# A change to a kernel

A Trainium2 kernel in raw Bass. Each change is traced through the code before it is run; then its result is given, and at the end why.

## The inputs

From the reference program:

~~~python
kernel_name = 'mk_decoder_postln_d1_seqx_r4_4f60dd'
~~~

The reference program's inputs, by name, type and shape:

~~~text
x: float32 [4, 512, 256]
ctx_1024: float32 [4, 512, 256]
L0_attn_q_w: float32 [256, 256]
L0_attn_k_w: float32 [256, 256]
L0_attn_v_w: float32 [256, 256]
L0_attn_b_w: float32 [4, 256]
L0_attn_convq_w: float32 [256, 4]
L0_attn_convk_w: float32 [256, 4]
L0_attn_convv_w: float32 [256, 4]
L0_attn_fir_s: float32 [4, 64, 3]
L0_attn_fir_l: float32 [4, 64, 31]
L0_attn_fir_wd: float32 [4, 64, 64]
L0_attn_g1_w: float32 [512, 316]
L0_attn_g1_b: float32 [512]
L0_attn_g2_w: float32 [20, 512]
L0_attn_g2_b: float32 [20]
L0_attn_value_bias: float32 [4]
L0_attn_log_temp: float32 [4]
L0_attn_floor_logit: float32 [4]
L0_attn_onorm_w: float32 [64]
L0_attn_o_w: float32 [256, 256]
L0_xattn_Wq: float32 [256, 256]
L0_xattn_bq: float32 [256]
L0_xattn_Wk: float32 [256, 256]
L0_xattn_bk: float32 [256]
L0_xattn_Wv: float32 [256, 256]
L0_xattn_bv: float32 [256]
L0_xattn_Wo: float32 [256, 256]
L0_xattn_bo: float32 [256]
L0_ffn_w_gate: int32 [768, 256]
L0_ffn_w_up: int32 [768, 256]
L0_ffn_w_down: int32 [256, 768]
~~~

## The kernel

This version passes the check below. Parts that the changes do not touch are left out, as marked.

~~~python
from contextlib import ExitStack
import numpy as np
import concourse.bass as bass
from concourse import mybir
F32 = mybir.dt.float32
I32 = mybir.dt.int32
ALU = mybir.AluOpType
ACT = mybir.ActivationFunctionType
AX = mybir.AxisListType
P = 128
B, L, D = 4, 512, 256
H, DK = 4, 64
KT = D // P
TT = L // P
BT = B * TT
NJ = L // DK
CONV_K, FIR_S, FIR_L, FIR_W = 4, 3, 31, 64
LEVELS = 7
GH = 2 * D
NG = 5
HID = 768
MF = HID // P
# ... lines 23 to 30 left out
def shape_constants():
# ... lines 32 to 64 left out
    row = np.zeros((P, P)); row[0, 0] = L
    c["dc_row"] = row
    return {n: np.ascontiguousarray(a.astype(np.float32).reshape(P, -1)) for n, a in c.items()}
LATE_CONST = ("dft", "idft")
class Signal:
    def __init__(self, sem, per_round, base=0):
# ... lines 71 to 76 stand in the diff
        n = int(np.prod(shape))
        v = arena[:, at:at + n]
        if len(shape) == 2:
            v = v.rearrange("p (a b) -> p a b", a=shape[0])
        elif len(shape) == 3:
            v = v.rearrange("p (a b c) -> p a b c", a=shape[0], b=shape[1])
        elif len(shape) == 4:
            v = v.rearrange("p (a b c d) -> p a b c d", a=shape[0], b=shape[1], c=shape[2])
        out[name] = v
        at += n
    assert at <= arena.shape[1], (at, arena.shape)
    return out
def over_last(ap, n):
# ... lines 90 to 96 stand in the diff
        v.bn_stats(buf["ln"][:, t, :], x[:, t, :]).then_inc(sig["ln_st"].sem, 1)
    dve.wait_ge(sig["ln_st"].sem, sig["ln_st"].at(b, TT))
    v.memset(scratch, 0.0)
    for t in range(TT):
# ... lines 101 to 117 stand in the diff
        short = sb("short", [P, BT, D])
        delta = sb("delta", [P, BT, D])
        arena = sb("arena", [P, 29600])
        v_tiles = v_win[:, :, :].rearrange("p (t two) c -> p t two c", two=2)
        const_shapes = {n: a.shape[1] for n, a in shape_constants().items() if n not in LATE_CONST}
        const = {n: sb("c_" + n, [P, w]) for n, w in const_shapes.items()}
        ident = const["ident"]
        levels = const["levels"][:, :].rearrange("p (k c) -> p k c", k=LEVELS - 1)
        late = carve(v_win[:, :, :].rearrange("p t c -> p (t c)"), {
# ... lines 127 to 134 left out
        g1x_w = sb("g1x_w", [P, KT, GH])
        g1s_w = sb("g1s_w", [P, GH])
        g1_bias = sb("g1_bias", [P, GH // P])
        g2_w = sb("g2_w", [P, GH // P, NG * H])
        onorm = sb("onorm", [P, 1])
# ... lines 140 to 143 left out
        g2_bias = sb("g2_bias", [P, NG * H])
# ... lines 145 to 148 left out
        keep = sb("keep", [P, H])
        half_exp = sb("half_exp", [P, 2, 16])
# ... lines 151 to 154 left out
        scratch = sb("scratch", [P, 1])[:]
# ... lines 156 to 165 left out
        with nc.Block() as block:
            @block.sync
            def _(sp):
# ... lines 169 to 171 left out
                    sp.dma_start(A1["xT"], dr["xT"][b].rearrange("(k p) t -> p k t", p=P)).then_inc(s1["xT_in"].sem, 16)
# ... lines 173 to 202 left out
            def _(pe):
                def project(b):
                    pe.wait_ge(s1["xT_in"].sem, s1["xT_in"].at(b, 16))
                    for m in range(KT):
                        for k in range(KT):
                            i = nc.tensor.matmul(bank[m][:], qkv_w[:, k, (m + 4) * P:(m + 5) * P], A1["xT"][:, k, :],
                                                 start=(k == 0), stop=(k == KT - 1))
                        i.then_inc(s1["proj"].sem, 1)
# ... lines 211 to 238 left out
            def _(act):
# ... lines 240 to 261 left out
            def _(dve):
# ... lines 263 to 295 left out
            def _(pool):
# ... lines 297 to 329 left out
        with nc.Block() as block:
            @block.sync
            def _(sp):
# ... lines 333 to 335 left out
                    sp.dma_start(A2["xT"], dr["xT"][b].rearrange("(k p) t -> p k t", p=P)).then_inc(s2["xT_in"].sem, 16)
# ... lines 337 to 357 left out
            def _(pe):
                mm = nc.tensor.matmul
                def project(b, m):
                    if m == 0:
                        pe.wait_ge(s2["xT_in"].sem, s2["xT_in"].at(b, 16))
                    if m >= 2:
                        pe.wait_ge(s2["conv"].sem, s2["conv"].at(b, 3 * (m - 1)))
                    for k in range(KT):
                        i = mm(bank[m % 2][:], qkv_w[:, k, m * P:(m + 1) * P], A2["xT"][:, k, :],
                               start=(k == 0), stop=(k == KT - 1))
                    i.then_inc(s2["proj"].sem, 1)
# ... lines 369 to 403 left out
                        i = nc.tensor.transpose(turn_bank(TT + n)[:, h * P:(h + 1) * P], A2["X"][:, t, h, :], ident[:])
# ... lines 405 to 528 left out
            def _(act):
# ... lines 530 to 584 left out
            def _(dve):
# ... lines 586 to 593 left out
                def round_(b, more):
# ... lines 595 to 597 left out
                    flat = A2["k_tok"].rearrange("p t c -> p (t c)")
# ... lines 599 to 622 left out
                        v.tensor_tensor(A2["X"][:, t, :, :], A2["AL"][:, t, :, :], over_tiles(const["level0"][:], H),
                                        ALU.mult).then_inc(s2["x_first"].sem, 1)
                        dve.wait_ge(s2["x_first"].sem, s2["x_first"].at(b, 2 * t + 1))
                        v.tensor_tensor(A2["X"][:, t, :, :], A2["X"][:, t, :, :], over_tiles(ident[:], H),
                                        ALU.add).then_inc(s2["x_first"].sem, 1)
# ... lines 628 to 665 left out
                round_(B - 1, False)
            @block.gpsimd
            def _(pool):
                g = nc.gpsimd
                with pool.Fori(0, B) as b:
                    pool.wait_ge(s2["ss_eps"].sem, s2["ss_eps"].at(b, 2))
                    g.tensor_tensor(A2["rn"].rearrange("p a t h -> p (a t h)"), A2["ss"],
                                    half_exp[:, :, :].rearrange("p a n -> p (a n)"), ALU.pow).then_inc(s2["norms"].sem, 1)
                    pool.wait_ge(s2["norms"].sem, s2["norms"].at(b, 1))
# ... lines 675 to 692 stand in the diff
            elif n == 3:
                src = v_tiles[:, bass.ds(b * TT, TT), 1, :]
# ... lines 695 to 714 stand in the diff
                for n in ("xq_w", "xkv_w", "xo_w"):
                    sp.dma_start(late[n], dr[n + "T"].rearrange("(k p) n -> p k n", p=P)).then_inc(late_loaded.sem, 16)
# ... lines 717 to 912 stand in the diff
            "t3": (2, XH), "t4": (2, XH), "Es": (HALF,), "co": (L + 2,), "m8": (8,), "mr": (8,), "nb": (1,),
            "rep": (L + 2,), "ex": (L,), "e6": (TOPK,), "s6": (1,), "r6": (1,), "aeo": (L,), "AT": (4, XH),
            "AF": (3, 2, XH), "OF": (4, D), "Eb": (KT, HALF), "oT": (KT, L), "x1b": (TT, D), "xr": (TT, D),
            "ln": (TT, 6), "mv": (TT, 2), "ve": (TT,), "rs": (TT,)})
        free_4 = ("af", "at4_out", "ceo", "cf_mm", "co_out", "es_out", "ot_out", "res4", "x2_out")
        s4 = signals(4, {
# ... lines 919 to 921 left out
            "of_v": 2, "of_g": 2, "of": 2, "ot_mm": 2, "eb_out": 2, "ot_out": 4, "y4_mm": 2, "x1b_out": 1, "res4": 2,
            "ln_st": 9, "ln_rs": 1, "x2_out": 4, "sentinels": 0}, free_4)
        ab = lambda i: A4["PR"][:, i, :, :]
        with nc.Block() as block:
            @block.sync
            def _(sp):
# ... lines 928 to 931 left out
                    sp.dma_start(A4["ctx"], dr["ctx"][b].rearrange("(t p) d -> p t d", p=P)).then_inc(s4["ctx_in"].sem, 16)
            @block.tensor
            def _(pe):
                mm = nc.tensor.matmul
# ... lines 936 to 962 left out
                    pe.wait_ge(s4["res4"].sem, s4["res4"].at(b, 0))
# ... lines 964 to 1005 left out
            def _(act):
# ... lines 1007 to 1037 left out
            def _(dve):
                v = nc.vector
                dve.wait_ge(s4["sentinels"].sem, 2)
                with dve.Fori(0, B) as b:
                    x1 = delta[:, bass.ds(b * TT, TT), :]
                    dve.wait_ge(s4["x2_out"].sem, s4["x2_out"].at(b, 0))
# ... lines 1044 to 1094 left out
                    a1, a2, a3 = (A4["AF"][:, n, :, :] for n in range(3))
# ... lines 1096 to 1107 left out
                    v.tensor_tensor(A4["OF"][:, 0::2, :], ab(0), ab(1), ALU.subtract).then_inc(s4["of"].sem, 1)
                    v.tensor_tensor(A4["OF"][:, 1::2, :], ab(2), ab(3), ALU.add).then_inc(s4["of"].sem, 1)
                    for m in range(KT):
                        dve.wait_ge(s4["eb_out"].sem, s4["eb_out"].at(b, m + 1))
                        eb, od = A4["Eb"][:, m, :], bank[5 + m][:, HALF:L]
                        v.tensor_tensor(A4["oT"][:, m, 0:HALF], eb, od, ALU.add).then_inc(s4["ot_out"].sem, 1)
                        v.tensor_tensor(A4["oT"][:, m, HALF:L], eb, od, ALU.subtract).then_inc(s4["ot_out"].sem, 1)
                    dve.wait_ge(s4["x1b_out"].sem, s4["x1b_out"].at(b, 1))
                    for i2 in range(2):
                        dve.wait_ge(s4["y4_mm"].sem, s4["y4_mm"].at(b, i2 + 1))
# ... lines 1118 to 1124 stand in the diff
                g.memset(A4["co"][:, L:L + 2], -BIG).then_inc(s4["sentinels"].sem, 1)
                g.memset(A4["mr"], -BIG).then_inc(s4["sentinels"].sem, 1)
                with pool.Fori(0, B) as b:
                    c = A4["ctx"]
                    pool.wait_ge(s4["ctx_in"].sem, s4["ctx_in"].at(b, 16))
                    pool.wait_ge(s4["cf_mm"].sem, s4["cf_mm"].at(b, 0))
                    g.tensor_tensor(A4["ceo"][:, 0, :, :], c[:, 0:2, :], c[:, 2:4, :], ALU.add).then_inc(s4["ceo"].sem, 1)
                    g.tensor_tensor(A4["ceo"][:, 1, :, :], c[:, 0:2, :], c[:, 2:4, :], ALU.subtract).then_inc(s4["ceo"].sem, 1)
                    pool.wait_ge(s4["res4"].sem, s4["res4"].at(b, 0))
# ... lines 1134 to 1144 left out
                    pool.wait_ge(s4["ln_st"].sem, s4["ln_st"].at(b, 9))
                    g.tensor_tensor(A4["rs"], A4["ve"], half_exp[:, 0, 0:TT], ALU.pow).then_inc(s4["ln_rs"].sem, 1)
        A5 = carve(arena, {"wi": (3, KT * HID), "wg": (KT, HID), "wu": (KT, HID), "wd": (MF, D),
# ... lines 1148 to 1150 left out
        s5 = signals(5, {"w_in": 0, "w_f32": 0, "x2_copy": 1, "x_turned5": 2, "x2T_out": 2, "gate_mm": 6, "up_mm": 6,
                      "gate_silu": 6, "h_out": 6, "y5_mm": 2, "res5": 2, "ln_st": 9, "ln_rs": 1, "y_out": 4,
                      "stored": 16}, free_5)
        with nc.Block() as block:
            @block.sync
            def _(sp):
# ... lines 1157 to 1163 left out
                    sp.wait_ge(s5["y_out"].sem, s5["y_out"].at(b, 4))
# ... lines 1165 to 1167 left out
            def _(pe):
                mm = nc.tensor.matmul
# ... lines 1170 to 1185 left out
                    pe.wait_ge(s5["res5"].sem, s5["res5"].at(b, 0))
# ... lines 1187 to 1193 left out
            def _(act):
# ... lines 1195 to 1199 left out
                with act.Fori(0, B) as b:
# ... lines 1201 to 1203 left out
                    for m in range(MF):
                        act.wait_ge(s5["gate_mm"].sem, s5["gate_mm"].at(b, m + 1))
                        act.wait_ge(s5["h_out"].sem, s5["h_out"].at(b, m - 1 if m >= 2 else 0))
                        nc.scalar.activation(A5["sg"][:, m % 2, :], bank[2 + m % 2][:], ACT.Silu)\
                            .then_inc(s5["gate_silu"].sem, 1)
            @block.vector
            def _(dve):
                v = nc.vector
                with dve.Fori(0, B) as b:
                    for m in range(MF):
                        dve.wait_ge(s5["gate_silu"].sem, s5["gate_silu"].at(b, m + 1))
                        dve.wait_ge(s5["up_mm"].sem, s5["up_mm"].at(b, m + 1))
                        v.tensor_tensor(A5["hT"][:, m, :], A5["sg"][:, m % 2, :], bank[4 + m % 2][:], ALU.mult)\
                            .then_inc(s5["h_out"].sem, 1)
                    for i2 in range(2):
                        dve.wait_ge(s5["y5_mm"].sem, s5["y5_mm"].at(b, i2 + 1))
# ... lines 1220 to 1226 stand in the diff
                    pool.wait_ge(s5["res5"].sem, s5["res5"].at(b, 0))
                    nc.gpsimd.tensor_copy(A5["x2"], short[:, bass.ds(b * TT, TT), :]).then_inc(s5["x2_copy"].sem, 1)
                    pool.wait_ge(s5["ln_st"].sem, s5["ln_st"].at(b, 9))
                    nc.gpsimd.tensor_tensor(A5["rs"], A5["ve"], half_exp[:, 0, 0:TT], ALU.pow).then_inc(s5["ln_rs"].sem, 1)
def kernel(**inputs):
    import concourse.bacc as _bacc
    from concourse.bass_utils import run_bass_kernel_spmd as _run
    def turned(name):
        return np.ascontiguousarray(np.asarray(inputs[name]).T)
# ... lines 1236 to 1264 left out
    dr = {n: nc.dram_tensor("in_" + n, v.shape, mybir.dt.from_np(v.dtype), kind="ExternalInput").ap()
# ... lines 1266 to 1270 left out
~~~

## The check

Each version is built for the chip and then run in the instruction-level simulator with its race detector on. The run must end, and the outputs must be finite and agree with the reference within bounds. A version can fail by a data race, a semaphore race, a deadlock, NaN or inf, wrong values, a read of memory that it has not written, or a refusal by the build. The simulator fills memory that was never written with NaN and refuses most reads of bytes that still belong to an earlier tile. The race detector takes semaphore waits and drains, with what follows from them, as order. Queue order serves between TensorE's matmuls and transposes, except in the row-tile case below; on another engine it does not order a compute instruction's write after an earlier compute instruction's read, whatever the distance. It also counts as data races, when nothing orders them, two engines on one PSUM bank and 32-partition quadrant, reads included; two matmuls from different row tiles of one tiling mode into one bank and quadrant; and two Pool instructions in which different Q7 cores both read or both write the same 16 partitions, the cores being counted from each operand's start partition. A wait on an engine's compute instruction covers its earlier compute instructions. Most reads of SBUF or PSUM bytes last written under another tensor's name are refused, padding included.

## Change 1, to the kernel above

~~~diff
--- before.py
+++ after.py
@@ -71,6 +71,8 @@
         self.sem, self.n, self.base = sem, per_round, base
     def at(self, rnd, k):
         return rnd * self.n + (self.base + k)
+    def two_before(self, rnd):
+        return rnd * self.n + (self.base - self.n)
 def carve(arena, sizes, at=0):
     out = {}
     for name, shape in sizes.items():
@@ -90,7 +92,7 @@
     return ap.unsqueeze(len(ap.shape)).broadcast_to(list(ap.shape) + [n])
 def over_tiles(ap, n):
     return ap.unsqueeze(1).broadcast_to([ap.shape[0], n] + list(ap.shape[1:]))
-def layer_norm(dve, scratch, b, x, buf, sig, summed, dst, done):
+def norm_statistics(dve, scratch, b, x, buf, sig, summed):
     v = dve
     for t in range(TT):
         dve.wait_ge(sig[summed].sem, sig[summed].at(b, t // 2 + 1))
@@ -101,17 +103,18 @@
         v.bn_aggr(buf["mv"][:, t, :], buf["ln"][:, t, :]).then_inc(sig["ln_st"].sem, 1)
     dve.wait_ge(sig["ln_st"].sem, sig["ln_st"].at(b, 2 * TT))
     v.tensor_scalar(buf["ve"], buf["mv"][:, :, 1], 1e-5, None, ALU.add).then_inc(sig["ln_st"].sem, 1)
+def norm_apply(dve, b, x, buf, sig, dst, done):
     dve.wait_ge(sig["ln_rs"].sem, sig["ln_rs"].at(b, 1))
     for t in range(TT):
-        v.tensor_scalar(dst(t), x[:, t, :], buf["mv"][:, t, 0:1], buf["rs"][:, t:t + 1], ALU.subtract,
-                        ALU.mult).then_inc(sig[done].sem, 1)
+        dve.tensor_scalar(dst(t), x[:, t, :], buf["mv"][:, t, 0:1], buf["rs"][:, t:t + 1], ALU.subtract,
+                          ALU.mult).then_inc(sig[done].sem, 1)
 def layer(nc, dr, out):
     ctx = ExitStack()
     with ctx:
         def sb(name, shape, dt=F32):
             return ctx.enter_context(nc.sbuf_tensor(name, shape, dt))
-        def signals(stage, names, from_one):
-            return {n: Signal(ctx.enter_context(nc.semaphore(f"{n}_{stage}")), k, int(n in from_one))
+        def signals(stage, names, free, pair=False):
+            return {n: Signal(ctx.enter_context(nc.semaphore(f"{n}_{stage}")), k, (k * pair + 1) if n in free else 0)
                     for n, k in names.items()}
         bank = [ctx.enter_context(nc.psum_tensor(f"bank{i}", [P, 512], F32)) for i in range(8)]
         v_win = sb("v_win", [P, B * NJ, D])
@@ -675,18 +678,26 @@
                     g.tensor_tensor(A2["v_sc"].rearrange("p t (h c) -> p t h c", h=H),
                                     v_tiles[:, bass.ds(b * TT, TT), 1, :].rearrange("p t (h c) -> p t h c", h=H),
                                     over_last(A2["rn"][:, 1, :, :], DK), ALU.mult).then_inc(s2["v_scaled"].sem, 1)
-        A3 = carve(arena, {
-            "xT": (KT, L), "x": (TT, D), "st": (TT * 3, 3, H), "tw": (NJ, 3, H), "sw": (NJ, 24), "statT": (L,),
-            "hdnT": (GH // P, L), "lg": (TT, H, NG), "mx": (TT, H), "w": (TT, H, NG), "wsel": (2, TT, H),
-            "sqb": (2, 2048), "pwl": (TT, 2, D), "pv": (TT, D), "ps": (TT, D), "ssh": (TT * H,),
-            "rh": (TT * H,), "ln": (TT, 6), "mv": (TT, 2), "ve": (TT,), "rs": (TT,)}, at=B * NJ * D)
-        on, onT, xr = A3["pv"], A3["pwl"].rearrange("p t a c -> p (t a c)")[:, 0:KT * L].rearrange("p (k t) -> p k t", k=KT), A3["ps"]
-        free_3 = ("hdn_mm", "lg_steps", "oT_out", "o_norm", "sq_used", "res", "w_sel")
+        A3 = []
+        for u in range(2):
+            a3 = carve(arena, {
+                "xT": (KT, L), "x": (TT, D), "st": (TT * 3, 3, H), "tw": (NJ, 3, H), "sw": (NJ, 24), "statT": (L,),
+                "hdnT": (GH // P, L), "lg": (TT, H, NG), "mx": (TT, H), "w": (TT, H, NG), "wsel": (2, TT, H),
+                "sq_b": (1024,), "sq_a": (2048,), "pv": (TT, D), "ps": (TT, D), "ssh": (TT * H,),
+                "rh": (TT * H,), "ln": (TT, 6), "mv": (TT, 2), "ve": (TT,), "rs": (TT,)}, at=B * NJ * D + u * 10600)
+            a3["pwl"] = a3["hdnT"].rearrange("p k c -> p (k c)").rearrange("p (t a c) -> p t a c", t=TT, a=2)
+            a3["onT"] = a3["hdnT"][:, 0:KT, :]
+            a3["pd"] = a3["sq_a"][:, 0:TT * D].rearrange("p (t c) -> p t c", t=TT)
+            a3["on"], a3["xr"] = a3["pv"], a3["ps"]
+            A3.append(a3)
+        SEEN = (1, 0, 2, 3)
+        free_3 = ("hdn_mm", "oT_out", "o_norm", "sq_used", "res")
         s3 = signals(3, {
-            "x3_in": 32, "sq_out": 4, "red": 8, "sq_used": 4, "small": 4, "roots": 2, "sw_out": 2, "st_turned": 2, "st_out": 2,
-            "hdn_mm": 4, "gelu": 4, "lg_mm": 1, "lg_steps": 9, "lg_exp": 1, "w_twice": 1, "w_sel": 2, "p_wl": 2,
-            "p_v": 1, "p_sum": 4, "mix_mm": 2, "mix_sq": 2, "mix_ss": 3, "r_head": 1, "o_norm": 2, "o_turned": 2,
-            "oT_out": 2, "y_mm": 2, "res": 2, "ln_st": 9, "ln_rs": 1, "x1_out": 4, "zeros3": 0}, free_3)
+            "xT3_in": 16, "x3_in": 16, "sq_out": 4, "red": 8, "sq_used": 4, "small": 4, "roots": 2, "sw_out": 2,
+            "st_turned": 2, "st_out": 2, "hdn_mm": 4, "gelu": 4, "lg_mm": 1, "lg_pre": 4, "lg_exp": 1, "lg_post": 5,
+            "w_twice": 1, "w_sel": 2, "p_wl": 2, "p_v": 1, "p_sd": 2, "mix_mm": 2, "mix_sq": 2, "mix_ss": 3,
+            "r_head": 1, "o_turned": 2, "o_norm": 2, "oT_out": 2, "y_mm": 2, "res": 2, "ln_st": 9, "ln_rs": 1,
+            "x1_out": 4, "zeros3": 0}, free_3, pair=True)
         def branch(n, b):
             if n == 0:
                 src = wl[:, bass.ds(b * NJ, NJ), :]
@@ -695,20 +706,27 @@
             else:
                 src = [short, delta][n - 1][:, bass.ds(b * TT, TT), :]
             return src.rearrange("p t (h c) -> p t h c", h=H)
-        def stat(n, s):
+        def stat(u, n, s):
             if n == 0:
-                return A3["tw"][:, :, s, :]
-            return A3["st"].rearrange("p (t r) s h -> p t r s h", r=3)[:, :, n - 1, s, :]
+                return A3[u]["tw"][:, :, s, :]
+            return A3[u]["st"].rearrange("p (t r) s h -> p t r s h", r=3)[:, :, n - 1, s, :]
+        def squares_of(u, i):
+            T = NJ if SEEN[i] == 0 else TT
+            return A3[u][("sq_b", "sq_a")[i % 2]][:, 0:T * D].rearrange("p (t h c) -> p t h c", t=T, h=H)
+        mix_bank = lambda u, i2: bank[(6, 0)[u] + i2]
+        y_bank = lambda u, i2: bank[(4, 6)[u] + i2]
         with nc.Block() as block:
             @block.sync
             def _(sp):
                 for n in free_3:
-                    sp.sem_inc(s3[n].sem, 1)
-                with sp.Fori(0, B) as b:
-                    sp.wait_ge(s3["hdn_mm"].sem, s3["hdn_mm"].at(b, 0))
-                    sp.dma_start(A3["xT"], dr["xT"][b].rearrange("(k p) t -> p k t", p=P)).then_inc(s3["x3_in"].sem, 16)
-                    sp.wait_ge(s3["res"].sem, s3["res"].at(b, 0))
-                    sp.dma_start(A3["x"], dr["x"][b].rearrange("(t p) d -> p t d", p=P)).then_inc(s3["x3_in"].sem, 16)
+                    sp.sem_inc(s3[n].sem, s3[n].base)
+                with sp.Fori(0, B // 2) as pair:
+                    for u in range(2):
+                        b = pair * 2 + u
+                        sp.wait_ge(s3["hdn_mm"].sem, s3["hdn_mm"].two_before(b))
+                        sp.dma_start(A3[u]["xT"], dr["xT"][b].rearrange("(k p) t -> p k t", p=P)).then_inc(s3["xT3_in"].sem, 16)
+                        sp.wait_ge(s3["res"].sem, s3["res"].two_before(b))
+                        sp.dma_start(A3[u]["x"], dr["x"][b].rearrange("(t p) d -> p t d", p=P)).then_inc(s3["x3_in"].sem, 16)
                 sp.wait_ge(s3["p_v"].sem, s3["p_v"].at(B, 0))
                 for n in LATE_CONST:
                     sp.dma_start(late[n].rearrange("p k f -> p (k f)"), dr["c_" + n]).then_inc(late_loaded.sem, 16)
@@ -717,196 +735,295 @@
             @block.tensor
             def _(pe):
                 mm = nc.tensor.matmul
-                pe.wait_ge(s3["zeros3"].sem, 2)
-                with pe.Fori(0, B) as b:
+                def statistics(u, b):
                     pe.wait_ge(s3["sw_out"].sem, s3["sw_out"].at(b, 2))
                     pe.wait_ge(s3["roots"].sem, s3["roots"].at(b, 2))
-                    pe.wait_ge(s3["oT_out"].sem, s3["oT_out"].at(b, 0))
+                    if u == 0:
+                        pe.wait_ge(s3["o_norm"].sem, s3["o_norm"].at(b, 0))
+                    else:
+                        pe.wait_ge(s3["st_out"].sem, s3["st_out"].at(b, 0))
                     for j in range(NJ):
-                        i = mm(bank[1][64:88, j * DK:(j + 1) * DK], A3["sw"][:, j, :], const["fold"][:],
+                        i = mm(bank[1][64:88, j * DK:(j + 1) * DK], A3[u]["sw"][:, j, :], const["fold"][:],
                                start=True, stop=True)
                     i.then_inc(s3["st_turned"].sem, 1)
                     for t in range(TT):
                         i = nc.tensor.transpose(bank[0][0:36, t * P:(t + 1) * P],
-                                                A3["st"][:, 3 * t:3 * t + 3, :, :].rearrange("p r s h -> p (r s h)"), ident[:])
+                                                A3[u]["st"][:, 3 * t:3 * t + 3, :, :].rearrange("p r s h -> p (r s h)"), ident[:])
                     i.then_inc(s3["st_turned"].sem, 1)
-                    pe.wait_ge(s3["st_out"].sem, s3["st_out"].at(b, 2))
-                    pe.wait_ge(s3["x3_in"].sem, s3["x3_in"].at(b, 32))
-                    pe.wait_ge(s3["res"].sem, s3["res"].at(b, 0))
-                    for m in range(GH // P):
-                        if m >= 2:
-                            pe.wait_ge(s3["gelu"].sem, s3["gelu"].at(b, m - 1))
-                        for k in range(KT):
-                            mm(bank[2 + m % 2][:], g1x_w[:, k, m * P:(m + 1) * P], A3["xT"][:, k, :],
-                               start=(k == 0), stop=False)
-                        mm(bank[2 + m % 2][:], g1s_w[0:88, m * P:(m + 1) * P], A3["statT"][0:88, :],
-                           start=False, stop=True).then_inc(s3["hdn_mm"].sem, 1)
+                def hidden(u, b, m):
+                    if m == 0:
+                        pe.wait_ge(s3["xT3_in"].sem, s3["xT3_in"].at(b, 16))
+                        pe.wait_ge(s3["oT_out"].sem, s3["oT_out"].at(b - u, 0))
+                    if m >= 2:
+                        pe.wait_ge(s3["gelu"].sem, s3["gelu"].at(b, m - 1))
+                    elif u:
+                        pe.wait_ge(s3["gelu"].sem, s3["gelu"].at(b - 1, m + 3))
+                    for k in range(KT):
+                        mm(bank[2 + m % 2][:], g1x_w[:, k, m * P:(m + 1) * P], A3[u]["xT"][:, k, :],
+                           start=(k == 0), stop=False)
+                    if m == 0:
+                        pe.wait_ge(s3["st_out"].sem, s3["st_out"].at(b, 2))
+                    mm(bank[2 + m % 2][:], g1s_w[0:88, m * P:(m + 1) * P], A3[u]["statT"][0:88, :],
+                       start=False, stop=True).then_inc(s3["hdn_mm"].sem, 1)
+                def logits(u, b):
                     pe.wait_ge(s3["gelu"].sem, s3["gelu"].at(b, GH // P))
-                    pe.wait_ge(s3["lg_steps"].sem, s3["lg_steps"].at(b, 0))
+                    if u == 0:
+                        pe.wait_ge(s3["res"].sem, s3["res"].at(b, 0))
+                    else:
+                        pe.wait_ge(s3["lg_pre"].sem, s3["lg_pre"].at(b - 1, 1))
                     for t in range(TT):
                         for k in range(GH // P):
-                            i = mm(bank[4][:, t * NG * H:(t + 1) * NG * H], A3["hdnT"][:, k, t * P:(t + 1) * P],
+                            i = mm(bank[4][:, t * NG * H:(t + 1) * NG * H], A3[u]["hdnT"][:, k, t * P:(t + 1) * P],
                                    g2_w[:, k, :], start=(k == 0), stop=(k == GH // P - 1))
                     i.then_inc(s3["lg_mm"].sem, 1)
-                    pe.wait_ge(s3["lg_steps"].sem, s3["lg_steps"].at(b, 9))
-                    pe.wait_ge(s3["w_sel"].sem, s3["w_sel"].at(b, 0))
-                    wcol = A3["w"].rearrange("p t h g -> p (t h g)")
+                def twice(u, b):
+                    pe.wait_ge(s3["lg_post"].sem, s3["lg_post"].at(b, 5))
+                    if u:
+                        pe.wait_ge(s3["w_sel"].sem, s3["w_sel"].at(b, 0))
+                    wcol = A3[u]["w"].rearrange("p t h g -> p (t h g)")
                     mm(bank[5][:, 0:80], const["twice_even"][:], wcol, start=True, stop=True)
                     mm(bank[5][:, 80:160], const["twice_odd"][:], wcol, start=True, stop=True)\
                         .then_inc(s3["w_twice"].sem, 1)
+                def mix(u, b):
                     pe.wait_ge(s3["p_wl"].sem, s3["p_wl"].at(b, 2))
-                    pe.wait_ge(s3["p_sum"].sem, s3["p_sum"].at(b, 4))
-                    pe.wait_ge(s3["o_norm"].sem, s3["o_norm"].at(b, 0))
-                    for t in range(TT):
-                        o = bank[6 + t // 2][:, (t % 2) * D:(t % 2 + 1) * D]
-                        mm(o, ident[:], A3["ps"][:, t, :], start=True, stop=False)
-                        mm(o, const["fold_even"][:], A3["pwl"][:, t, 0, :], start=False, stop=False)
-                        i = mm(o, const["fold_odd"][:], A3["pwl"][:, t, 1, :], start=False, stop=True)
+                    pe.wait_ge(s3["p_v"].sem, s3["p_v"].at(b, 1))
+                    pe.wait_ge(s3["p_sd"].sem, s3["p_sd"].at(b, 2))
+                    if u:
+                        pe.wait_ge(s3["st_out"].sem, s3["st_out"].at(b, 2))
+                    for t in range(TT):
+                        o = mix_bank(u, t // 2)[:, (t % 2) * D:(t % 2 + 1) * D]
+                        mm(o, ident[:], A3[u]["pv"][:, t, :], start=True, stop=False)
+                        mm(o, ident[:], A3[u]["ps"][:, t, :], start=False, stop=False)
+                        mm(o, ident[:], A3[u]["pd"][:, t, :], start=False, stop=False)
+                        mm(o, const["fold_even"][:], A3[u]["pwl"][:, t, 0, :], start=False, stop=False)
+                        i = mm(o, const["fold_odd"][:], A3[u]["pwl"][:, t, 1, :], start=False, stop=True)
                         if t % 2:
                             i.then_inc(s3["mix_mm"].sem, 1)
+                def turn_o(u, b):
                     pe.wait_ge(s3["o_norm"].sem, s3["o_norm"].at(b, 2))
+                    if u:
+                        pe.wait_ge(s3["oT_out"].sem, s3["oT_out"].at(b, 0))
                     for k in range(KT):
                         for t in range(TT):
-                            i = nc.tensor.transpose(bank[k][:, t * P:(t + 1) * P], on[:, t, k * P:(k + 1) * P], ident[:])
+                            i = nc.tensor.transpose(bank[2 + k][:, t * P:(t + 1) * P], A3[u]["on"][:, t, k * P:(k + 1) * P],
+                                                    ident[:])
                         i.then_inc(s3["o_turned"].sem, 1)
+                def project(u, b):
                     pe.wait_ge(s3["oT_out"].sem, s3["oT_out"].at(b, 2))
                     for t in range(TT):
                         for k in range(KT):
-                            i = mm(bank[2 + t // 2][:, (t % 2) * D:(t % 2 + 1) * D], onT[:, k, t * P:(t + 1) * P],
+                            i = mm(y_bank(u, t // 2)[:, (t % 2) * D:(t % 2 + 1) * D], A3[u]["onT"][:, k, t * P:(t + 1) * P],
                                    ow_w[:, k, :], start=(k == 0), stop=(k == KT - 1))
                         if t % 2:
                             i.then_inc(s3["y_mm"].sem, 1)
+                pe.wait_ge(s3["zeros3"].sem, 4)
+                with pe.Fori(0, B // 2) as pair:
+                    b0, b1 = pair * 2, pair * 2 + 1
+                    statistics(0, b0)
+                    for m in range(GH // P):
+                        hidden(0, b0, m)
+                    logits(0, b0)
+                    statistics(1, b1)
+                    hidden(1, b1, 0)
+                    hidden(1, b1, 1)
+                    twice(0, b0)
+                    hidden(1, b1, 2)
+                    hidden(1, b1, 3)
+                    logits(1, b1)
+                    mix(0, b0)
+                    twice(1, b1)
+                    mix(1, b1)
+                    turn_o(0, b0)
+                    project(0, b0)
+                    turn_o(1, b1)
+                    project(1, b1)
             @block.scalar
             def _(act):
                 a = nc.scalar.activation
-                act.wait_ge(s3["zeros3"].sem, 2)
-                with act.Fori(0, B) as b:
-                    for n in range(4):
-                        act.wait_ge(s3["sq_used"].sem, s3["sq_used"].at(b, n - 1 if n >= 2 else 0))
-                        T = NJ if n == 0 else TT
-                        a(A3["sqb"][:, n % 2, 0:T * D].rearrange("p (t h c) -> p t h c", t=T, h=H), branch(n, b),
-                          ACT.Square).then_inc(s3["sq_out"].sem, 1)
+                def square(u, b, i):
+                    act.wait_ge(s3["sq_used"].sem, s3["sq_used"].two_before(b) if i < 2 else s3["sq_used"].at(b, i - 1))
+                    a(squares_of(u, i), branch(SEEN[i], b), ACT.Square).then_inc(s3["sq_out"].sem, 1)
+                def roots(u, b):
                     act.wait_ge(s3["small"].sem, s3["small"].at(b, 4))
-                    a(A3["tw"][:, :, 1, :], A3["tw"][:, :, 1, :], ACT.Sqrt).then_inc(s3["roots"].sem, 1)
-                    a(A3["st"][:, :, 1, :], A3["st"][:, :, 1, :], ACT.Sqrt).then_inc(s3["roots"].sem, 1)
+                    a(A3[u]["tw"][:, :, 1, :], A3[u]["tw"][:, :, 1, :], ACT.Sqrt).then_inc(s3["roots"].sem, 1)
+                    a(A3[u]["st"][:, :, 1, :], A3[u]["st"][:, :, 1, :], ACT.Sqrt).then_inc(s3["roots"].sem, 1)
+                def statistics_out(u, b):
                     act.wait_ge(s3["st_turned"].sem, s3["st_turned"].at(b, 1))
-                    nc.scalar.copy(A3["statT"][64:88, :], bank[1][64:88, :]).then_inc(s3["st_out"].sem, 1)
+                    nc.scalar.copy(A3[u]["statT"][64:88, :], bank[1][64:88, :]).then_inc(s3["st_out"].sem, 1)
                     act.wait_ge(s3["st_turned"].sem, s3["st_turned"].at(b, 2))
-                    nc.scalar.copy(A3["statT"][0:36, :], bank[0][0:36, :]).then_inc(s3["st_out"].sem, 1)
-                    for m in range(GH // P):
-                        act.wait_ge(s3["hdn_mm"].sem, s3["hdn_mm"].at(b, m + 1))
-                        a(A3["hdnT"][:, m, :], bank[2 + m % 2][:], ACT.Gelu, bias=g1_bias[:, m:m + 1])\
-                            .then_inc(s3["gelu"].sem, 1)
-                    act.wait_ge(s3["lg_steps"].sem, s3["lg_steps"].at(b, 4))
-                    a(A3["lg"], A3["lg"], ACT.Exp).then_inc(s3["lg_exp"].sem, 1)
+                    nc.scalar.copy(A3[u]["statT"][0:36, :], bank[0][0:36, :]).then_inc(s3["st_out"].sem, 1)
+                def gelu(u, b, m):
+                    act.wait_ge(s3["hdn_mm"].sem, s3["hdn_mm"].at(b, m + 1))
+                    a(A3[u]["hdnT"][:, m, :], bank[2 + m % 2][:], ACT.Gelu, bias=g1_bias[:, m:m + 1])\
+                        .then_inc(s3["gelu"].sem, 1)
+                def exp(u, b):
+                    act.wait_ge(s3["lg_pre"].sem, s3["lg_pre"].at(b, 4))
+                    a(A3[u]["lg"], A3[u]["lg"], ACT.Exp).then_inc(s3["lg_exp"].sem, 1)
+                def mix_squares(u, b):
                     for i2 in range(2):
                         act.wait_ge(s3["mix_mm"].sem, s3["mix_mm"].at(b, i2 + 1))
-                        a(A3["sqb"][:, i2, 0:2 * D], bank[6 + i2][:], ACT.Square).then_inc(s3["mix_sq"].sem, 1)
+                        a(A3[u]["sq_b"][:, i2 * 2 * D:(i2 + 1) * 2 * D], mix_bank(u, i2)[:], ACT.Square)\
+                            .then_inc(s3["mix_sq"].sem, 1)
+                def turned_out(u, b):
                     for k in range(KT):
                         act.wait_ge(s3["o_turned"].sem, s3["o_turned"].at(b, k + 1))
-                        a(onT[:, k, :], bank[k][:], ACT.Copy, scale=onorm[:, 0:1]).then_inc(s3["oT_out"].sem, 1)
+                        a(A3[u]["onT"][:, k, :], bank[2 + k][:], ACT.Copy, scale=onorm[:, 0:1]).then_inc(s3["oT_out"].sem, 1)
+                act.wait_ge(s3["zeros3"].sem, 4)
+                with act.Fori(0, B // 2) as pair:
+                    b0, b1 = pair * 2, pair * 2 + 1
+                    for i in range(4):
+                        square(0, b0, i)
+                    square(1, b1, 0)
+                    square(1, b1, 1)
+                    roots(0, b0)
+                    statistics_out(0, b0)
+                    square(1, b1, 2)
+                    square(1, b1, 3)
+                    for m in range(GH // P):
+                        gelu(0, b0, m)
+                    roots(1, b1)
+                    statistics_out(1, b1)
+                    exp(0, b0)
+                    for m in range(GH // P):
+                        gelu(1, b1, m)
+                    exp(1, b1)
+                    mix_squares(0, b0)
+                    mix_squares(1, b1)
+                    turned_out(0, b0)
+                    turned_out(1, b1)
             @block.vector
             def _(dve):
                 v = nc.vector
-                dve.wait_ge(s3["zeros3"].sem, 2)
-                with dve.Fori(0, B) as b:
-                    for n in range(4):
-                        T = NJ if n == 0 else TT
-                        v.tensor_reduce(stat(n, 0), branch(n, b), AX.X, ALU.add).then_inc(s3["red"].sem, 1)
-                        v.tensor_reduce(stat(n, 2), branch(n, b), AX.X, ALU.max,
-                                        apply_absolute_value=True).then_inc(s3["red"].sem, 1)
-                        dve.wait_ge(s3["sq_out"].sem, s3["sq_out"].at(b, n + 1))
-                        v.tensor_reduce(stat(n, 1), A3["sqb"][:, n % 2, 0:T * D].rearrange("p (t h c) -> p t h c", t=T, h=H),
-                                        AX.X, ALU.add).then_inc(s3["sq_used"].sem, 1)
+                def reduce_branch(u, b, i):
+                    n = SEEN[i]
+                    v.tensor_reduce(stat(u, n, 0), branch(n, b), AX.X, ALU.add).then_inc(s3["red"].sem, 1)
+                    v.tensor_reduce(stat(u, n, 2), branch(n, b), AX.X, ALU.max,
+                                    apply_absolute_value=True).then_inc(s3["red"].sem, 1)
+                    dve.wait_ge(s3["sq_out"].sem, s3["sq_out"].at(b, i + 1))
+                    v.tensor_reduce(stat(u, n, 1), squares_of(u, i), AX.X, ALU.add).then_inc(s3["sq_used"].sem, 1)
+                def small(u, b):
                     dve.wait_ge(s3["red"].sem, s3["red"].at(b, 8))
                     dve.wait_ge(s3["sq_used"].sem, s3["sq_used"].at(b, 4))
-                    for s in (A3["tw"], A3["st"]):
+                    for s in (A3[u]["tw"], A3[u]["st"]):
                         v.tensor_scalar(s[:, :, 0, :], s[:, :, 0, :], 1.0 / DK, None, ALU.mult).then_inc(s3["small"].sem, 1)
                         v.tensor_scalar(s[:, :, 1, :], s[:, :, 1, :], 1.0 / DK, 1e-8, ALU.mult, ALU.max)\
                             .then_inc(s3["small"].sem, 1)
+                def filters_apart(u, b):
                     dve.wait_ge(s3["roots"].sem, s3["roots"].at(b, 1))
                     dve.wait_ge(s3["small"].sem, s3["small"].at(b, 4))
-                    tw = A3["tw"].rearrange("p j s h -> p j (s h)")
-                    v.tensor_copy(A3["sw"][0:DK, :, 0:12], tw[0:DK, :, :]).then_inc(s3["sw_out"].sem, 1)
-                    v.tensor_copy(A3["sw"][DK:P, :, 12:24], tw[DK:P, :, :]).then_inc(s3["sw_out"].sem, 1)
-                    lg, w = A3["lg"], A3["w"]
-                    flat = lambda x: x.rearrange("p t h g -> p t (h g)")
-                    groups = lambda x: x.rearrange("p t h g -> p (t h) g")
-                    mx = A3["mx"].rearrange("p t h -> p (t h)")
+                    tw = A3[u]["tw"].rearrange("p j s h -> p j (s h)")
+                    v.tensor_copy(A3[u]["sw"][0:DK, :, 0:12], tw[0:DK, :, :]).then_inc(s3["sw_out"].sem, 1)
+                    v.tensor_copy(A3[u]["sw"][DK:P, :, 12:24], tw[DK:P, :, :]).then_inc(s3["sw_out"].sem, 1)
+                flat = lambda x: x.rearrange("p t h g -> p t (h g)")
+                groups = lambda x: x.rearrange("p t h g -> p (t h) g")
+                def softmax_before(u, b):
+                    lg, mx = A3[u]["lg"], A3[u]["mx"].rearrange("p t h -> p (t h)")
                     dve.wait_ge(s3["lg_mm"].sem, s3["lg_mm"].at(b, 1))
                     v.tensor_tensor(flat(lg), bank[4][:, 0:80].rearrange("p (t n) -> p t n", t=TT),
-                                    over_tiles(g2_bias[:], TT), ALU.add).then_inc(s3["lg_steps"].sem, 1)
-                    dve.wait_ge(s3["lg_steps"].sem, s3["lg_steps"].at(b, 1))
+                                    over_tiles(g2_bias[:], TT), ALU.add).then_inc(s3["lg_pre"].sem, 1)
+                    dve.wait_ge(s3["lg_pre"].sem, s3["lg_pre"].at(b, 1))
                     v.tensor_tensor(flat(lg), flat(lg), over_tiles(inv_temp5[:, :, :].rearrange("p h g -> p (h g)"), TT),
-                                    ALU.mult).then_inc(s3["lg_steps"].sem, 1)
-                    dve.wait_ge(s3["lg_steps"].sem, s3["lg_steps"].at(b, 2))
-                    v.tensor_reduce(mx, groups(lg), AX.X, ALU.max).then_inc(s3["lg_steps"].sem, 1)
-                    dve.wait_ge(s3["lg_steps"].sem, s3["lg_steps"].at(b, 3))
-                    v.tensor_tensor(groups(lg), groups(lg), over_last(mx, NG), ALU.subtract).then_inc(s3["lg_steps"].sem, 1)
+                                    ALU.mult).then_inc(s3["lg_pre"].sem, 1)
+                    dve.wait_ge(s3["lg_pre"].sem, s3["lg_pre"].at(b, 2))
+                    v.tensor_reduce(mx, groups(lg), AX.X, ALU.max).then_inc(s3["lg_pre"].sem, 1)
+                    dve.wait_ge(s3["lg_pre"].sem, s3["lg_pre"].at(b, 3))
+                    v.tensor_tensor(groups(lg), groups(lg), over_last(mx, NG), ALU.subtract).then_inc(s3["lg_pre"].sem, 1)
+                def softmax_after(u, b):
+                    lg, w, mx = A3[u]["lg"], A3[u]["w"], A3[u]["mx"].rearrange("p t h -> p (t h)")
                     dve.wait_ge(s3["lg_exp"].sem, s3["lg_exp"].at(b, 1))
-                    v.tensor_reduce(mx, groups(lg), AX.X, ALU.add).then_inc(s3["lg_steps"].sem, 1)
-                    dve.wait_ge(s3["lg_steps"].sem, s3["lg_steps"].at(b, 5))
-                    v.reciprocal(mx, mx).then_inc(s3["lg_steps"].sem, 1)
-                    dve.wait_ge(s3["lg_steps"].sem, s3["lg_steps"].at(b, 6))
-                    v.tensor_tensor(A3["mx"], A3["mx"], over_tiles(keep[:], TT), ALU.mult).then_inc(s3["lg_steps"].sem, 1)
-                    dve.wait_ge(s3["lg_steps"].sem, s3["lg_steps"].at(b, 7))
-                    v.tensor_tensor(groups(w), groups(lg), over_last(mx, NG), ALU.mult).then_inc(s3["lg_steps"].sem, 1)
-                    dve.wait_ge(s3["lg_steps"].sem, s3["lg_steps"].at(b, 8))
+                    v.tensor_reduce(mx, groups(lg), AX.X, ALU.add).then_inc(s3["lg_post"].sem, 1)
+                    dve.wait_ge(s3["lg_post"].sem, s3["lg_post"].at(b, 1))
+                    v.reciprocal(mx, mx).then_inc(s3["lg_post"].sem, 1)
+                    dve.wait_ge(s3["lg_post"].sem, s3["lg_post"].at(b, 2))
+                    v.tensor_tensor(A3[u]["mx"], A3[u]["mx"], over_tiles(keep[:], TT), ALU.mult).then_inc(s3["lg_post"].sem, 1)
+                    dve.wait_ge(s3["lg_post"].sem, s3["lg_post"].at(b, 3))
+                    v.tensor_tensor(groups(w), groups(lg), over_last(mx, NG), ALU.mult).then_inc(s3["lg_post"].sem, 1)
+                    dve.wait_ge(s3["lg_post"].sem, s3["lg_post"].at(b, 4))
                     w4 = w[:, :, :, 0:NG - 1]
                     v.tensor_tensor(w4, w4, over_tiles(over_last(floor[:], NG - 1), TT), ALU.add)\
-                        .then_inc(s3["lg_steps"].sem, 1)
-                    dve.wait_ge(s3["lg_steps"].sem, s3["lg_steps"].at(b, 9))
-                    v.tensor_tensor(A3["pv"].rearrange("p t (h c) -> p t h c", h=H), branch(3, b),
-                                    over_last(w[:, :, :, 4], DK), ALU.mult).then_inc(s3["p_v"].sem, 1)
+                        .then_inc(s3["lg_post"].sem, 1)
+                def weigh(u, b):
+                    dve.wait_ge(s3["lg_post"].sem, s3["lg_post"].at(b, 5))
+                    v.tensor_tensor(A3[u]["pv"].rearrange("p t (h c) -> p t h c", h=H), branch(3, b),
+                                    over_last(A3[u]["w"][:, :, :, 4], DK), ALU.mult).then_inc(s3["p_v"].sem, 1)
                     dve.wait_ge(s3["w_twice"].sem, s3["w_twice"].at(b, 1))
                     tw2 = bank[5][:, 0:160].rearrange("p (j h g) -> p j h g", h=H, g=NG)
-                    ws = A3["wsel"].rearrange("p a t h -> p (a t) h")
+                    ws = A3[u]["wsel"].rearrange("p a t h -> p (a t) h")
                     v.tensor_copy(ws[0:DK], tw2[0:DK, :, :, 2]).then_inc(s3["w_sel"].sem, 1)
                     v.tensor_copy(ws[DK:P], tw2[DK:P, :, :, 1]).then_inc(s3["w_sel"].sem, 1)
                     dve.wait_ge(s3["w_sel"].sem, s3["w_sel"].at(b, 2))
                     for a in range(2):
-                        v.tensor_tensor(A3["pwl"][:, :, a, :].rearrange("p t (h c) -> p t h c", h=H),
+                        v.tensor_tensor(A3[u]["pwl"][:, :, a, :].rearrange("p t (h c) -> p t h c", h=H),
                                         wl.rearrange("p (t a) (h c) -> p t a h c", a=2, h=H)[:, bass.ds(b * TT, TT), a, :, :],
-                                        over_last(A3["wsel"][:, a, :, :], DK), ALU.mult).then_inc(s3["p_wl"].sem, 1)
+                                        over_last(A3[u]["wsel"][:, a, :, :], DK), ALU.mult).then_inc(s3["p_wl"].sem, 1)
+                def head_sums(u, b):
                     for i2 in range(2):
                         dve.wait_ge(s3["mix_sq"].sem, s3["mix_sq"].at(b, i2 + 1))
-                        v.tensor_reduce(A3["ssh"][:, i2 * 8:i2 * 8 + 8],
-                                        A3["sqb"][:, i2, 0:2 * D].rearrange("p (g c) -> p g c", c=DK), AX.X, ALU.add)\
-                            .then_inc(s3["mix_ss"].sem, 1)
+                        v.tensor_reduce(A3[u]["ssh"][:, i2 * 8:i2 * 8 + 8],
+                                        A3[u]["sq_b"][:, i2 * 2 * D:(i2 + 1) * 2 * D].rearrange("p (g c) -> p g c", c=DK),
+                                        AX.X, ALU.add).then_inc(s3["mix_ss"].sem, 1)
                     dve.wait_ge(s3["mix_ss"].sem, s3["mix_ss"].at(b, 2))
-                    v.tensor_scalar(A3["ssh"], A3["ssh"], 1.0 / DK, 1e-5, ALU.mult, ALU.add).then_inc(s3["mix_ss"].sem, 1)
+                    v.tensor_scalar(A3[u]["ssh"], A3[u]["ssh"], 1.0 / DK, 1e-5, ALU.mult, ALU.add).then_inc(s3["mix_ss"].sem, 1)
+                def head_norm(u, b):
                     dve.wait_ge(s3["r_head"].sem, s3["r_head"].at(b, 1))
                     for i2 in range(2):
-                        v.tensor_tensor(on[:, 2 * i2:2 * i2 + 2, :].rearrange("p t (h c) -> p (t h) c", h=H),
-                                        bank[6 + i2][:].rearrange("p (g c) -> p g c", c=DK),
-                                        over_last(A3["rh"][:, i2 * 8:i2 * 8 + 8], DK), ALU.mult).then_inc(s3["o_norm"].sem, 1)
+                        v.tensor_tensor(A3[u]["on"][:, 2 * i2:2 * i2 + 2, :].rearrange("p t (h c) -> p (t h) c", h=H),
+                                        mix_bank(u, i2)[:].rearrange("p (g c) -> p g c", c=DK),
+                                        over_last(A3[u]["rh"][:, i2 * 8:i2 * 8 + 8], DK), ALU.mult).then_inc(s3["o_norm"].sem, 1)
+                def residual(u, b):
+                    dve.wait_ge(s3["x3_in"].sem, s3["x3_in"].at(b, 16))
                     for i2 in range(2):
                         dve.wait_ge(s3["y_mm"].sem, s3["y_mm"].at(b, i2 + 1))
-                        v.tensor_tensor(xr[:, 2 * i2:2 * i2 + 2, :], A3["x"][:, 2 * i2:2 * i2 + 2, :],
-                                        bank[2 + i2][:].rearrange("p (t c) -> p t c", t=2), ALU.add).then_inc(s3["res"].sem, 1)
-                    layer_norm(dve, scratch, b, xr, A3, s3, "res", lambda t: delta[:, b * TT + t, :], "x1_out")
+                        v.tensor_tensor(A3[u]["xr"][:, 2 * i2:2 * i2 + 2, :], A3[u]["x"][:, 2 * i2:2 * i2 + 2, :],
+                                        y_bank(u, i2)[:].rearrange("p (t c) -> p t c", t=2), ALU.add).then_inc(s3["res"].sem, 1)
+                    norm_statistics(dve, scratch, b, A3[u]["xr"], A3[u], s3, "res")
+                dve.wait_ge(s3["zeros3"].sem, 4)
+                with dve.Fori(0, B // 2) as pair:
+                    b0, b1 = pair * 2, pair * 2 + 1
+                    for i in range(4):
+                        reduce_branch(0, b0, i)
+                    small(0, b0)
+                    reduce_branch(1, b1, 0)
+                    filters_apart(0, b0)
+                    for i in range(1, 4):
+                        reduce_branch(1, b1, i)
+                    small(1, b1)
+                    filters_apart(1, b1)
+                    for u, b in ((0, b0), (1, b1)):
+                        softmax_before(u, b)
+                        softmax_after(u, b)
+                        weigh(u, b)
+                    head_sums(0, b0)
+                    head_norm(0, b0)
+                    head_sums(1, b1)
+                    head_norm(1, b1)
+                    residual(0, b0)
+                    residual(1, b1)
+                    for u, b in ((0, b0), (1, b1)):
+                        norm_apply(dve, b, A3[u]["xr"], A3[u], s3, lambda t: delta[:, b * TT + t, :], "x1_out")
             @block.gpsimd
             def _(pool):
                 g = nc.gpsimd
-                g.memset(A3["sw"], 0.0).then_inc(s3["zeros3"].sem, 1)
-                g.memset(A3["statT"], 0.0).then_inc(s3["zeros3"].sem, 1)
-                with pool.Fori(0, B) as b:
-                    pool.wait_ge(s3["lg_steps"].sem, s3["lg_steps"].at(b, 9))
-                    ps, pd = A3["ps"], A3["sqb"][:, 0, 0:TT * D].rearrange("p (t c) -> p t c", t=TT)
-                    heads = lambda x: x.rearrange("p t (h c) -> p t h c", h=H)
-                    g.tensor_tensor(heads(ps), branch(1, b), over_last(A3["w"][:, :, :, 0], DK), ALU.mult)\
-                        .then_inc(s3["p_sum"].sem, 1)
-                    g.tensor_tensor(heads(pd), branch(2, b), over_last(A3["w"][:, :, :, 3], DK), ALU.mult)\
-                        .then_inc(s3["p_sum"].sem, 1)
-                    pool.wait_ge(s3["p_sum"].sem, s3["p_sum"].at(b, 2))
-                    g.tensor_tensor(ps, ps, pd, ALU.add).then_inc(s3["p_sum"].sem, 1)
-                    pool.wait_ge(s3["p_sum"].sem, s3["p_sum"].at(b, 3))
-                    pool.wait_ge(s3["p_v"].sem, s3["p_v"].at(b, 1))
-                    g.tensor_tensor(ps, ps, A3["pv"], ALU.add).then_inc(s3["p_sum"].sem, 1)
-                    pool.wait_ge(s3["mix_ss"].sem, s3["mix_ss"].at(b, 3))
-                    g.tensor_tensor(A3["rh"], A3["ssh"], half_exp[:, 0, :], ALU.pow).then_inc(s3["r_head"].sem, 1)
-                    pool.wait_ge(s3["ln_st"].sem, s3["ln_st"].at(b, 9))
-                    g.tensor_tensor(A3["rs"], A3["ve"], half_exp[:, 0, 0:TT], ALU.pow).then_inc(s3["ln_rs"].sem, 1)
+                heads = lambda x: x.rearrange("p t (h c) -> p t h c", h=H)
+                for u in range(2):
+                    g.memset(A3[u]["sw"], 0.0).then_inc(s3["zeros3"].sem, 1)
+                    g.memset(A3[u]["statT"], 0.0).then_inc(s3["zeros3"].sem, 1)
+                with pool.Fori(0, B // 2) as pair:
+                    for u in range(2):
+                        b = pair * 2 + u
+                        pool.wait_ge(s3["lg_post"].sem, s3["lg_post"].at(b, 5))
+                        g.tensor_tensor(heads(A3[u]["ps"]), branch(1, b), over_last(A3[u]["w"][:, :, :, 0], DK), ALU.mult)\
+                            .then_inc(s3["p_sd"].sem, 1)
+                        g.tensor_tensor(heads(A3[u]["pd"]), branch(2, b), over_last(A3[u]["w"][:, :, :, 3], DK), ALU.mult)\
+                            .then_inc(s3["p_sd"].sem, 1)
+                    for u in range(2):
+                        b = pair * 2 + u
+                        pool.wait_ge(s3["mix_ss"].sem, s3["mix_ss"].at(b, 3))
+                        g.tensor_tensor(A3[u]["rh"], A3[u]["ssh"], half_exp[:, 0, :], ALU.pow).then_inc(s3["r_head"].sem, 1)
+                    for u in range(2):
+                        b = pair * 2 + u
+                        pool.wait_ge(s3["ln_st"].sem, s3["ln_st"].at(b, 9))
+                        g.tensor_tensor(A3[u]["rs"], A3[u]["ve"], half_exp[:, 0, 0:TT], ALU.pow).then_inc(s3["ln_rs"].sem, 1)
         A4 = carve(arena, {
             "xeo": (2, 2, D), "ctx": (TT, D), "ceo": (2, 2, D), "XFT": (KT, 512), "CFT": (KT, 512), "QF": (4, D),
             "KVF": (4, 2 * D), "PR": (4, 2, D), "RD": (4, 2, XH), "CC": (2, 2, XH), "t1": (2, XH), "t2": (2, XH),
@@ -1118,7 +1235,8 @@
                         v.tensor_tensor(A4["xr"][:, 2 * i2:2 * i2 + 2, :], A4["x1b"][:, 2 * i2:2 * i2 + 2, :],
                                         bank[[7, 0][i2]][:].rearrange("p (t c) -> p t c", t=2), ALU.add)\
                             .then_inc(s4["res4"].sem, 1)
-                    layer_norm(dve, scratch, b, A4["xr"], A4, s4, "res4", lambda t: short[:, b * TT + t, :], "x2_out")
+                    norm_statistics(dve, scratch, b, A4["xr"], A4, s4, "res4")
+                    norm_apply(dve, b, A4["xr"], A4, s4, lambda t: short[:, b * TT + t, :], "x2_out")
             @block.gpsimd
             def _(pool):
                 g = nc.gpsimd
@@ -1220,7 +1338,8 @@
                         v.tensor_tensor(A5["xr"][:, 2 * i2:2 * i2 + 2, :], A5["x2"][:, 2 * i2:2 * i2 + 2, :],
                                         bank[6 + i2][:].rearrange("p (t c) -> p t c", t=2), ALU.add).then_inc(s5["res5"].sem, 1)
                     dve.wait_ge(s5["stored"].sem, s5["stored"].at(b, 0))
-                    layer_norm(dve, scratch, b, A5["xr"], A5, s5, "res5", lambda t: A5["y"][:, t, :], "y_out")
+                    norm_statistics(dve, scratch, b, A5["xr"], A5, s5, "res5")
+                    norm_apply(dve, b, A5["xr"], A5, s5, lambda t: A5["y"][:, t, :], "y_out")
             @block.gpsimd
             def _(pool):
                 with pool.Fori(0, B) as b:
~~~

### Trace

1. The hunks in order.
   - `Signal.two_before` is added: `rnd*n + base - n`.
   - `layer_norm` splits into `norm_statistics` and `norm_apply`.
   - `signals` gives free names base 1, or k+1 with `pair=True`.
   - `A3` becomes two copies, 10600 words apart. `pwl` and `onT` alias `hdnT`, `pd` aliases `sq_a`, `on` is `pv` and `xr` is `ps`.
   - The stage-3 semaphores change: `x3_in` (32) splits into `xT3_in` and `x3_in` (16 each), `lg_steps` into `lg_pre`/`lg_post`, and `p_sum` becomes `p_sd`.
   - All five stage-3 engine programs run B // 2 pairs. Mix banks are 6,7 and 0,1; y banks are 4,5 and 6,7.
   - Stages 4 and 5 call the two norm halves back to back.

2. Space. One copy holds 1024+1024+144+96+192+512 = 2992; +2048 (`hdnT`) = 5040; +80+16+80+32 = 5248; +1024+2048 = 8320; +1024+1024 = 10368; +16+16+24+8+4+4 = 10440 words. That is under 10600. The second copy ends at 8192+10600+10440 = 29232 of 29600, so `carve` accepts it.

3. Counter arithmetic. `hdn_mm` has n = 4 and base 5, and SP adds 5. `two_before(0)` = 1, `two_before(1)` = 5, `two_before(2)` = 9 (round 0 done), `two_before(3)` = 13 (rounds 0 and 1 done). `at(b, 0)` still means every earlier round is finished. The helper computes what its name says.

4. Does the interleaving deadlock?
   - ACT's `roots(0)` needs `small(0)`, which DVE reaches after four reductions whose squares ACT has already issued. DVE's `reduce_branch(1, b1, 0)` needs square(1,0), which precedes `roots(0)`.
   - Square(1,2) needs `sq_used` from `reduce_branch(1, b1, 0)`, which sits before `filters_apart(0)`.
   - PE's `twice(0)` needs `lg_post(b0)` 5 and so `exp(0)`; ACT issues that after `statistics_out(1)`, which PE's `statistics(1)` has fed.
   - `gelu(1)` follows `exp(0)`, and `hidden(1, b1, 2)` follows `twice(0)`. DVE's `softmax_before(1)` needs `logits(1)`, which PE places before `mix(0)`. Pool's second `p_sd` pair precedes `r_head`, as DVE's order does. No cycle appears.

5. PSUM banks.
   - Banks 0,1: `statistics(0)` waits `o_norm.at(b0, 0)`, behind last pair's mix readers; `statistics(1)` waits `st_out.at(b1, 0)`; `mix(1)` waits `st_out.at(b1, 2)`.
   - Banks 2,3: `gelu.at(b - 1, m + 3)` frees them for copy 1, and `oT_out` covers the transposes.
   - Bank 4: `res`, then `lg_pre.at(b - 1, 1)`. Bank 5: `res`, then `w_sel.at(b, 0)`.
   - `project(0)` reuses 4,5 after `o_norm(b0, 2)`, which DVE issues behind `weigh(1)`. `project(1)` reuses 6,7 behind `o_norm(b1, 2)`; `mix_sq` reached DVE before that. Each bank's last reader is covered.

6. Aliases in SBUF.
   - `pwl` over `hdnT`: DVE waits `lg_mm`, after the logits matmuls read it. `onT`: ACT has waited `mix_mm`, after PE read `pwl`.
   - `on` over `pv`: `r_head` depends on `mix_sq` and `mix_mm`. `xr` over `ps`: DVE waits `y_mm`, downstream of the mix.
   - `pd` over `sq_a`: `lg_post` 5 follows the last square reduction.
   - Next pair's square into `sq_b` waits only `two_before`, which does not itself name `head_sums`. ACT's earlier wait on `o_turned(b1, 2)` follows PE's wait on `o_norm(b1, 2)`, issued behind `head_sums`, so that write is ordered.

7. Norm halves. Is `mv`, read by `norm_apply`, rewritten by the next pair's `bn_aggr` with only queue order between? DVE waits on its own `red.at(b, 8)` first, and that covers the earlier reads. `rs` is rewritten by Pool only after `ln_st` 9 of the later round. The `scratch` memset of copy 0 is covered by the wait for `ln_st.at(b, 2 * TT)` before copy 1's.

8. Input DMAs: SP waits `two_before(0)` = 1, then issues `A3[0]["xT"]` with `.then_inc(s3["xT3_in"].sem, 16)`. Next come `res.two_before(0)` and `A3[0]["x"]` on `x3_in`. For u = 1, `hdn_mm.two_before(1)` = 5, which SP's own `sem_inc` already supplied. `A3[1]["xT"]` is therefore issued at once, on the same `xT3_in`.

9. The reader: `hidden(0, b0, 0)` does `pe.wait_ge(s3["xT3_in"].sem, s3["xT3_in"].at(b, 16))`, a wait for 16. Two DMAs, worth 16 each, can be in flight then. Can the second fill that count? The Trainium skill's DMA page says completion is not FIFO per issuing engine, and that two in-flight DMAs sharing one semaphore can satisfy the first one's wait before its data has landed. SP's only waits between the two issues are the free-buffer waits of step 8; neither waits for the first transfer to complete.

10. Did the old code have this ambiguity? It put `xT` and `x` on one semaphore but waited for all 32. The next round's DMA stood behind `hdn_mm.at(b, 0)`, hence behind that wait. The new split removes that separation. `x3_in` repeats the fault: `A3[1]["x"]` waits `res.two_before(1)` = 1 + (3 − 2) = 2... checking the terms, n = 2 and base 3, so 1·2 + 3 − 2 = 3, the base itself. It is open at once, while DVE's `residual(0)` waits for 16.

11. Middle and last trips. For b = 2, `two_before(2)` = 9 needs only round 0's hidden layers. That transfer may be in flight while PE waits `xT3_in` ≥ 32 for round 1. For b = 3 the issue needs 13, and PE's wait of 48 for round 2 can meet round 3's increments. The ambiguity recurs in both pairs.

12. Remaining places. The other split counters are each raised by one engine in program order. `zeros3` is awaited at its full total of 4. The late loads still follow `p_v.at(B, 0)`. Pool operands remain in SBUF.

13. Weighing: the banks, aliases and queue orders close. The shared `xT3_in`, met first, and `x3_in` do not: a wait for 16 can be met by increments of either of two unordered DMAs. This exists on the first pair whatever the compute timing, and should surface as a semaphore race, with the unordered `xT` read as its consequence. The remaining doubt is whether the simulator treats DMAs of one SP queue as completing in order.

Verdict before the run: it fails with a semaphore race (chance of passing: 21 in 100).

### Result

The version failed with a semaphore race.

~~~text
SemaphoreRace: PE (I-3426) waits for semaphore $159 xT3_in_3 >= 16, which can be met by SP (I-3357) (incremented it to 16) and also by SP (I-3375) (incremented it to 32): on hardware the wait may pass after either.
~~~

## Trying a fix

Step 9 names it: PE's wait for 16 is `hidden(0, b0, 0)`, SP's increments to 16 and 32 are the `xT` loads of copies 0 and 1. Step 10's `x3_in` repeats it. SP must see both loads land before issuing the next pair of loads.

~~~diff
--- before.py
+++ after.py
@@ -728,4 +728,6 @@
                         sp.wait_ge(s3["res"].sem, s3["res"].two_before(b))
                         sp.dma_start(A3[u]["x"], dr["x"][b].rearrange("(t p) d -> p t d", p=P)).then_inc(s3["x3_in"].sem, 16)
+                        sp.wait_ge(s3["xT3_in"].sem, s3["xT3_in"].at(b, 16))
+                        sp.wait_ge(s3["x3_in"].sem, s3["x3_in"].at(b, 16))
                 sp.wait_ge(s3["p_v"].sem, s3["p_v"].at(B, 0))
                 for n in LATE_CONST:
~~~

Each later load's increment now follows the increments counted by every earlier wait, so the waits for 16, 32, 48 and 64 have one meaning on both semaphores. The new waits depend only on transfers already issued, so they add no cycle; counts and space stay as they were. The two loads of one round still overlap, on separate semaphores. The remaining risk is a second fault in the long rewrite that this early stop hid. Chance of passing: 85 in 100.

The patched version passed the check.

The run confirms that the race is gone with nothing else failing; no chip ran it. The fault is cured with more order than needed: copy 1's `xT` load waits for copy 0's `x`, so the two copies' loads no longer overlap. "SP must see both loads land" is too strong: per-copy semaphores would also do. "The two loads of one round still overlap" is not assured, as `res` may separate them. No run tested `x3_in` alone.

## Why change 1 failed

The rule: an increment that a wait did not count is safe when it is ordered after the wait or after the increments that the wait counted; the second load's was ordered after neither. The kernel before waited for all 32 and held the next round's load behind `hdn_mm.at(b, 0)`.

A chip can be harmed: the Trainium skill's DMA page reports stale partitions on trn2 from this pattern, so the matmuls could read `xT` before it has landed. This kernel was not run on one.

The trace in hindsight. The verdict was right. Steps 8 and 9 decide it. Step 10 first writes "1 + (3 − 2) = 2" for `res.two_before(1)`; the value is 1·2 + 3 − 2 = 3, which the same step substitutes. The same step says that the new split removes the separation; what removes it is `two_before` in place of `at(b, 0)`, which lets the next load be issued before the earlier wait has passed. The other numbers recount correctly: 10440 words per copy, the end at 29232, and thresholds 1, 5, 9 and 13.

The result settles the doubt in step 13: the checker does not let issue order on SP's queue decide which load meets the wait. Step 10's second fault, on `x3_in`, follows from the code, but the message reports only `xT3_in`; the patched version orders both. The recurrences of step 11 were not run separately.

To carry over. When a change double-buffers a DMA load so that the next load can be issued before the previous one's wait has passed, check that the two buffers do not count on one semaphore unless the second issue waits for the first transfer to land or each wait takes the total of the loads that can be in flight; a wait for the first 16 does not tell which transfer has landed.
